# A change to a kernel

A Trainium2 kernel in Tile for eight cores. Each change is traced through the code before it is run; then its result is given, and at the end why.

## The inputs

From the reference program:

~~~python
kernel_name = 'mk_sandwich_d1_jaxref_r4_922294'
~~~

The reference program's inputs, by name, type and shape, before any split over the cores:

~~~text
L0_attn_x: bfloat16 [4, 2048, 256]
L0_attn_w_q: bfloat16 [256, 256]
L0_attn_w_k: bfloat16 [256, 256]
L0_attn_w_v: bfloat16 [256, 256]
L0_attn_w_o: bfloat16 [256, 256]
L0_attn_b_o: bfloat16 [256]
L0_ffn_gate_w: bfloat16 [8, 256]
L0_ffn_gate_b: bfloat16 [8]
L0_ffn_w1: bfloat16 [8, 512, 256]
L0_ffn_b1: bfloat16 [8, 512]
L0_ffn_w3: bfloat16 [8, 512, 256]
L0_ffn_b3: bfloat16 [8, 512]
L0_ffn_w2: bfloat16 [8, 256, 256]
L0_ffn_b2: bfloat16 [8, 256]
L0_ffn_sw1: bfloat16 [512, 256]
L0_ffn_sb1: bfloat16 [512]
L0_ffn_sw3: bfloat16 [512, 256]
L0_ffn_sb3: bfloat16 [512]
L0_ffn_sw2: bfloat16 [256, 256]
L0_ffn_sb2: bfloat16 [256]
~~~

## The kernel

This version passes the check below.

~~~python
from collections import deque
import numpy as np
import concourse.bass as bass
import concourse.tile as tile
from concourse import mybir
from concourse.kernels.custom_comms.mesh import tile_mesh_allgather_device
F32 = mybir.dt.float32
BF = mybir.dt.bfloat16
I32 = mybir.dt.int32
AF = mybir.ActivationFunctionType
OP = mybir.AluOpType
AX = mybir.AxisListType
D = 256
S = 2048
NQ = 1024
NE = 8
BIG = 3.0e38
ALL = [list(range(8))]
def input_shard_spec():
    e = ("core_a", "core_b", "hbm")
    return {
        "L0_attn_x": (("core_a", "core_b"), None, None),
        "L0_ffn_w1": (e, None, None),
        "L0_ffn_w3": (e, None, None),
        "L0_ffn_w2": (e, None, None),
        "L0_ffn_sw1": (e, None),
        "L0_ffn_sw3": (e, None),
        "L0_ffn_sw2": (e, None),
        "L0_ffn_b1": (e, None),
        "L0_ffn_b3": (e, None),
        "L0_ffn_sb1": (e,),
        "L0_ffn_sb3": (e,),
    }
def _key_tok(kt, c):
    p = np.arange(128)
    i = 64 * kt + (p % 64)
    return 2 * i + np.where(p < 64, c, 1 - c)
def _masks():
    m = np.zeros((2, 128, 192), np.float32)
    for c in range(2):
        k = _key_tok(2, c)[:, None]
        t = 2 * (128 + np.arange(64))[None, :] + c
        m[c, :, 0:64] = np.where(k <= t, BIG, 0.0)
        k = _key_tok(1, c)[:, None]
        t = 2 * np.arange(128)[None, :] + c
        m[c, :, 64:192] = np.where((k <= t) | ((k < 196) & (t < 196)), BIG, 0.0)
    return m
def _consts():
    c = np.zeros((128, 133), np.float32)
    c[:, 0:128] = np.eye(128)
    for j in range(4):
        c[32 * j + 16, 129 + j] = 1.0
        c[32 * j + 16, 128] = 1.0
    return c
def kernel(tc, ins, outs):
    nc = tc.nc
    nc_v, nc_s, nc_t, nc_g = nc.vector, nc.scalar, nc.tensor, nc.gpsimd
    x_in = ins["L0_attn_x"]
    out = outs[0]
    pid = nc.partition_id()
    par = pid % 2
    opar = 1 - par
    mask_d = nc.inline_tensor(_masks(), name="mask_c")
    const_d = nc.inline_tensor(_consts(), name="const_c")
    with tc.sbuf_pool(name="w", bufs=1) as wp, tc.sbuf_pool(name="mo", bufs=2) as mp, \
            tc.psum_pool(name="sc", bufs=2) as scp, tc.psum_pool(name="hp", bufs=2) as hp, \
            tc.psum_pool(name="yp", bufs=1) as yp, tc.psum_pool(name="vp", bufs=1) as vp:
        tmpc = tc.sbuf_pool(name="tmp", bufs=1)
        tp = tmpc.__enter__()
        xv = x_in[0].rearrange("(k i two) d -> two i k d", i=64, two=2)
        def load_x(a):
            xk = tp.tile([128, 4, D], BF, name="xk", bufs=4)
            nc.sync.dma_start(xk[0:64], xv[bass.ds(par, 1), :, a:a + 4, :].rearrange("o i k d -> (o i) k d"))
            nc.sync.dma_start(xk[64:128], xv[bass.ds(opar, 1), :, a:a + 4, :].rearrange("o i k d -> (o i) k d"))
            return xk
        cst = wp.tile([128, 133], BF, name="cst")
        nc_g.dma_start(cst[:], const_d[:, :])
        xks = [load_x(0)]
        wn = tp.tile([128, 4, 2, D], BF, name="wn")
        for n, k in ((1, "w_k"), (0, "w_q"), (2, "w_v"), (3, "w_o")):
            nc.scalar.dma_start(wn[:, n], ins["L0_attn_" + k].rearrange("(a p) d -> p a d", p=128))
        en = tp.tile([128, 2, 4, D], BF, name="en")
        bcol = tp.tile([128, 2, 4, 1], BF, name="bcol")
        e2 = tp.tile([128, 2, D], BF, name="e2")
        sn = tp.tile([32, 2, 2, D], BF, name="sn")
        scol = tp.tile([32, 2, 2, 1], BF, name="scol")
        s2 = tp.tile([32, D], BF, name="s2")
        for n in range(2):
            k = ("1", "3")[n]
            ev_ = ins["L0_ffn_w" + k][0].rearrange("(a p two) d -> p two a d", p=128, two=2)
            nc.sync.dma_start(en[:, n].rearrange("p (q a) d -> p q a d", q=2), ev_)
        for n in range(2):
            k = ("1", "3")[n]
            bv_ = ins["L0_ffn_b" + k][0].rearrange("(a p two) -> p two a", p=128, two=2)
            nc.sync.dma_start(bcol[:, n].rearrange("p (q a) o -> p q a o", q=2), bv_[:, :, :, None])
            nc.sync.dma_start(sn[:, n], ins["L0_ffn_sw" + k].rearrange("(p two) d -> p two d", two=2))
            nc.sync.dma_start(scol[:, n], ins["L0_ffn_sb" + k].rearrange("(p two) -> p two", two=2)[:, :, None])
        nc.sync.dma_start(e2[:], ins["L0_ffn_w2"][0].rearrange("(a p) f -> p a f", p=128))
        nc.sync.dma_start(s2[:], ins["L0_ffn_sw2"][:, :])
        for a in (4, 8, 12):
            xks.append(load_x(a))
        xo = wp.tile([128, 8, D], BF, name="xo")
        xq = x_in[0].rearrange("(k i two) d -> two i k d", i=128, two=2)
        nc.sync.dma_start(xo[:], xq[bass.ds(par, 1)].rearrange("o i k d -> (o i) k d"))
        kone = wp.tile([128, 1], F32, name="kone")
        nc_v.tensor_copy(kone[:], cst[:, 128:129])
        msk = wp.tile([128, 192], BF, name="msk")
        nc_g.dma_start(msk[:], mask_d[bass.ds(par, 1), :, :].rearrange("o p f -> (o p) f"))
        ident = cst[:, 0:128]
        sel4 = cst[:, 129:133]
        gn = wp.tile([8, D], BF, name="gn")
        nc_g.dma_start(gn[:], ins["L0_ffn_gate_w"][:, :])
        gb = wp.tile([128, 8], F32, name="gb")
        nc_g.dma_start(gb[:], ins["L0_ffn_gate_b"][None, :].to_broadcast([128, 8]))
        b2n = wp.tile([9, D], BF, name="b2n")
        nc_g.dma_start(b2n[0:8], ins["L0_ffn_b2"][:, :])
        nc_g.dma_start(b2n[8:9], ins["L0_ffn_sb2"][None, :])
        def hb(shape, dt, name):
            return hp.tile(shape, dt, name=name, tag="h")
        def big(shape, dt, name):
            return scp.tile(shape, dt, name=name, tag="sc")
        ev = [0]
        inloop = [False]
        def evac(o, i, bias=None):
            ev[0] += 1
            if ev[0] % 2 == 0:
                if bias is None:
                    nc_s.copy(o, i)
                else:
                    nc_s.activation(o, i, AF.Identity, bias=bias)
            else:
                if bias is None:
                    nc_v.tensor_copy(o, i)
                else:
                    nc_v.tensor_scalar(o, i, bias, None, OP.add)
        def rstd(v, n, tagp):
            y = mp.tile([128, n], F32, name=tagp + "y")
            ve = mp.tile([128, n], F32, name=tagp + "ve")
            t = mp.tile([128, n], F32, name=tagp + "t")
            nc_v.tensor_scalar(ve[:], v, 1e-5, None, OP.add)
            nc_v.tensor_scalar(y[:].bitcast(I32), ve[:].bitcast(I32), -0.5, 1597463007.0, OP.mult, OP.add)
            for _ in range(2):
                nc_v.scalar_tensor_tensor(t[:], y[:], -0.5, y[:], OP.mult, OP.mult)
                nc_v.tensor_tensor(t[:], t[:], ve[:], OP.mult)
                nc_v.scalar_tensor_tensor(y[:], t[:], 1.5, y[:], OP.add, OP.mult)
            return y
        def stats(srcs, tagp):
            n = len(srcs)
            bs = mp.tile([128, n, 6], F32, name=tagp + "bs")
            mv = mp.tile([128, n, 2], F32, name=tagp + "mv")
            for i, s_ in enumerate(srcs):
                nc_v.bn_stats(bs[:, i, :], s_)
                nc_v.bn_aggr(mv[:, i, :], bs[:, i, :])
            return mv, rstd(mv[:, :, 1], n, tagp)
        wqk = tp.tile([128, 2, 2, 512], BF, name="wqk")
        nc_g.memset(wqk[:], 0.0)
        wv = tp.tile([128, 2, D], BF, name="wv")
        wo = wp.tile([128, 4, D], BF, name="wo")
        won = tp.tile([128, 2, 16, 32], BF, name="won")
        nc_g.memset(won[:], 0.0)
        KT = wp.tile([128, 4, S], BF, name="KT")
        QT = wp.tile([128, 4, NQ], BF, name="QT")
        V = wp.tile([128, 16, 16, 32], BF, name="V")
        nc_g.memset(V[:, :, :, 16:32], 0.0)
        nc_g.memset(V[:, :, :, 16:17], 1.0)
        def prep_attn():
            for n in (1, 0, 2):
                ps = big([128, 2, 2, 128], BF, "wtp")
                for dk in range(2):
                    for a in range(2):
                        nc_t.transpose(ps[:, dk, a, :], wn[:, n, a, 128 * dk:128 * dk + 128], ident)
                if n < 2:
                    evac(wqk[:, n].rearrange("p k (h m) -> p k h m", m=32)[:, :, :, 0:16],
                         ps[:].rearrange("p k a (h m) -> p k (a h) m", m=16))
                else:
                    evac(wv[:].rearrange("p a f -> p (a f)"), ps[:].rearrange("p k a f -> p (k a f)"))
        def prep_wo():
            nc_v.tensor_copy(won[:, :, :, 0:16], wn[:, 3].rearrange("p a (h m) -> p a h m", m=16))
            for b in range(2):
                ps = hb([128, 2, 2, 128], BF, "wtp2")
                for g in range(2):
                    for a in range(2):
                        nc_t.transpose(ps[:, g, a, :], won[:, a].rearrange("p h m -> p (h m)")[:, 128 * (2 * b + g):128 * (2 * b + g) + 128], ident)
                evac(wo[:, 2 * b:2 * b + 2].rearrange("p g o -> p (g o)"), ps[:].rearrange("p g a o -> p (g a o)"))
            nc.sync.dma_start(wo[16:17, 0, :], ins["L0_attn_b_o"][None, :])
        def stage(a):
            xk = xks[a]
            mv, rs = stats([xk[:, i, :] for i in range(4)], "l1")
            xl = tp.tile([128, 4, D], BF, name="xl", bufs=2)
            for i in range(4):
                eng = nc_v if a == 0 or i % 2 else nc_g
                eng.tensor_scalar(xl[:, i], xk[:, i], mv[:, i, 0:1], rs[:, i:i + 1], OP.subtract, OP.mult)
            yield
            xT = tp.tile([128, 2, 512], BF, name="xT", bufs=2)
            ps = big([128, 2, 4, 128], BF, "xtp")
            for i in range(4):
                for dk in range(2):
                    nc_t.transpose(ps[:, dk, i, :], xl[:, i, 128 * dk:128 * dk + 128], ident)
            evac(xT[:].rearrange("p k f -> p (k f)"), ps[:].rearrange("p k u f -> p (k u f)"))
            yield
            c0 = 512 * a
            xq_ = [xT[:, dk].rearrange("p (k f) -> p k f", f=128)[:, :, 0:64] for dk in range(2)]
            for g in range(0, 4, 2):
                ps = big([128, 2, 512], F32, "kps")
                for w in range(2):
                    for dk in range(2):
                        nc_t.matmul(ps[:, w], wqk[:, 1, dk, 128 * (g + w):128 * (g + w) + 128], xT[:, dk], start=dk == 0, stop=dk == 1)
                evac(KT[:, g:g + 2, c0:c0 + 512], ps[:], kone[:, 0:1])
                yield
            ps = big([128, 4, 256], F32, "qps")
            for g in range(4):
                for dk in range(2):
                    nc_t.matmul(ps[:, g], wqk[:, 0, dk, 128 * g:128 * g + 128], xq_[dk], start=dk == 0, stop=dk == 1)
            evac(QT[:, :, 256 * a:256 * a + 256], ps[:])
            yield
            ps = big([128, 4, D], F32, "vps")
            for w in range(4):
                for dk in range(2):
                    nc_t.matmul(ps[:, w], xT[:, dk, 128 * w:128 * w + 128], wv[:, dk], start=dk == 0, stop=dk == 1)
            evac(V[:, 4 * a:4 * a + 4, :, 0:16], ps[:].rearrange("p w (h m) -> p w h m", m=16))
            yield
        WC = 2880
        mine = wp.tile([128, WC], BF, name="mine")
        wall = wp.tile([128, 8, WC], BF, name="wall")
        wsh = wp.tile([128, 2, 2, 2, 256], BF, name="wsh")
        gT = wp.tile([128, 2, 8], BF, name="gT")
        def prep_experts():
            ec0 = tp.tile([128, 2, 4], F32, name="ec0")
            nc_v.tensor_copy(ec0[:], en[:, :, :, 0])
            for n in range(2):
                for t in range(4):
                    (nc_g if t % 2 else nc_v).tensor_scalar(en[:, n, t], en[:, n, t], ec0[:, n, t:t + 1], None, OP.subtract)
            nc_v.tensor_copy(en[:, :, :, 0:1], bcol[:])
            sc0 = tp.tile([32, 2, 2], F32, name="sc0")
            nc_v.tensor_copy(sc0[:], sn[:, :, :, 0])
            for n in range(2):
                for q in range(2):
                    nc_g.tensor_scalar(sn[:, n, q], sn[:, n, q], sc0[:, n, q:q + 1], None, OP.subtract)
            nc_v.tensor_copy(sn[:, :, :, 0:1], scol[:])
            yield
            for n in range(2):
                for dk in range(2):
                    ps = hb([128, 4, 128], BF, "etp")
                    for t in range(4):
                        nc_t.transpose(ps[:, t], en[:, n, t, 128 * dk:128 * dk + 128], ident)
                    evac(mine[:, 1024 * n + 512 * dk:1024 * n + 512 * dk + 512], ps[:].rearrange("p t f -> p (t f)"))
                    yield
            ps = hb([128, 2, 2, 128], BF, "etp2")
            for fk in range(2):
                for a in range(2):
                    nc_t.transpose(ps[:, fk, a], e2[:, a, 128 * fk:128 * fk + 128], ident)
            evac(mine[:, 2048:2560], ps[:].rearrange("p k a f -> p (k a f)"))
            yield
            ps = hb([128, 320], BF, "etp3")
            for n in range(2):
                for dk in range(2):
                    for q in range(2):
                        o_ = 128 * n + 64 * dk + 32 * q
                        nc_t.transpose(ps[:, o_:o_ + 32], sn[:, n, q, 128 * dk:128 * dk + 128], ident[0:32, 0:32])
            for fk in range(2):
                nc_t.transpose(ps[:, 256 + 32 * fk:256 + 32 * fk + 32], s2[:, 128 * fk:128 * fk + 128], ident[0:32, 0:32])
            evac(mine[:, 2560:2880], ps[:])
            yield
            tile_mesh_allgather_device(tc, wall[:], mine[:], "R p f -> S p R f", replica_groups=ALL)
        def prep_rest():
            ps = hb([128, 2, 8], BF, "gtp")
            for dk in range(2):
                nc_t.transpose(ps[:, dk], gn[:, 128 * dk:128 * dk + 128], ident[0:8, 0:8])
            nc_v.tensor_copy(gT[:], ps[:])
            for n in range(2):
                for dk in range(2):
                    for q in range(2):
                        o_ = 2560 + 128 * n + 64 * dk + 32 * q
                        nc_g.tensor_copy(wsh[:, n, dk, q].rearrange("p (r f) -> p r f", f=32), wall[:, :, o_:o_ + 32])
        def w13(e, n, dk, par_, half):
            if e < 8:
                o_ = 1024 * n + 512 * dk + 256 * par_ + 128 * half
                return wall[:, e, o_:o_ + 128]
            return wsh[:, n, dk, par_, 128 * half:128 * half + 128]
        def w2(e, fk):
            if e < 8:
                return wall[:, e, 2048 + 256 * fk:2048 + 256 * fk + 256]
            return wall[:, :, 2816 + 32 * fk:2816 + 32 * fk + 32]
        cw_d = nc.dram_tensor("cw_d", [4, 8, 256], BF)
        def post(c, ctx):
            q0, nq, T = 256 * c, 256, 2
            tail = c == 3
            at = hb([128, T, D], F32, "at")
            for t in range(T):
                for hg in range(4):
                    nc_t.matmul(at[:, t], ctx[hg][:, 128 * t:128 * t + 128], wo[:, hg], start=hg == 0, stop=hg == 3)
            mv, rs = stats([at[:, t] for t in range(T)], "l2")
            x1 = mp.tile([128, T, D], F32, name="x1")
            for t in range(T):
                nc_v.tensor_scalar(x1[:, t], at[:, t], mv[:, t, 0:1], rs[:, t:t + 1], OP.subtract, OP.mult)
            yield
            nc_v.tensor_tensor(x1[:], x1[:], xo[:, q0 // 128:q0 // 128 + T], OP.add)
            yield
            mv, rs = stats([x1[:, t] for t in range(T)], "l3")
            xt = mp.tile([128, T, D], BF, name="xt")
            for t in range(T):
                nc_v.tensor_scalar(xt[:, t], x1[:, t], mv[:, t, 0:1], rs[:, t:t + 1], OP.subtract, OP.mult)
            yield
            xtT = mp.tile([128, 2, nq], BF, name="xtT")
            ps = hb([128, 2, T, 128], BF, "xtps")
            for t in range(T):
                for dk in range(2):
                    nc_t.transpose(ps[:, dk, t], xt[:, t, 128 * dk:128 * dk + 128], ident)
            nc_v.tensor_copy(xtT[:].rearrange("p k f -> p (k f)"), ps[:].rearrange("p k t f -> p (k t f)"))
            yield
            lg = hb([128, T, 8], F32, "lg")
            for t in range(T):
                for dk in range(2):
                    nc_t.matmul(lg[:, t], xtT[:, dk, 128 * t:128 * t + 128], gT[:, dk], start=dk == 0, stop=dk == 1)
            nc_g.memset(xtT[0:1, 0, :], 1.0)
            late_ = {}
            moeq.append(moe(c, x1, xtT, late_))
            mx = mp.tile([128, T, 1], F32, name="mx")
            pr = mp.tile([128, T, 8], F32, name="pr")
            bi = mp.tile([128, T, 8], F32, name="bi")
            m8 = mp.tile([128, T, 8], F32, name="m8")
            su = mp.tile([128, T, 1], F32, name="su")
            cwb = mp.tile([128, T, 9], BF, name="cwb")
            nc_g.memset(cwb[:, :, 8:9], 1.0)
            nc_v.tensor_reduce(out=mx[:, :, 0], in_=lg[:], axis=AX.X, op=OP.max)
            nc_v.tensor_tensor(pr[:], lg[:], mx[:].to_broadcast([128, T, 8]), OP.subtract)
            nc_s.activation(pr[:], pr[:], AF.Exp)
            nc_v.tensor_reduce(out=su[:, :, 0], in_=pr[:], axis=AX.X, op=OP.add)
            nc_v.reciprocal(su[:], su[:])
            nc_v.tensor_tensor(pr[:], pr[:], su[:].to_broadcast([128, T, 8]), OP.mult)
            nc_v.tensor_tensor(bi[:], pr[:], gb[:, None, :].to_broadcast([128, T, 8]), OP.add)
            for t in range(T):
                nc_v.max(m8[:, t], bi[:, t])
            nc_v.tensor_tensor(bi[:], bi[:], m8[:, :, 1:2].to_broadcast([128, T, 8]), OP.is_ge)
            nc_v.tensor_tensor(cwb[:, :, 0:8], bi[:], pr[:], OP.mult)
            yield
            cwT = mp.tile([9, nq], BF, name="cwT")
            ps = hb([9, T, 128], BF, "cwt")
            for t in range(T):
                nc_t.transpose(ps[:, t], cwb[:, t], ident)
            nc_v.tensor_copy(cwT[:], ps[:].rearrange("p t f -> p (t f)"))
            cwB = mp.tile([128, 8, nq], BF, name="cwB")
            cwH = mp.tile([8, nq], BF, name="cwH")
            nc_v.tensor_scalar(cwH[:], cwT[0:8, :], 0.5, None, OP.mult)
            nc.sync.dma_start(cw_d[c], cwH[:])
            nc.sync.dma_start(cwB[:], cw_d[c:c + 1].to_broadcast([128, 8, nq]))
            yield
            late_.update(cwT=cwT, cwB=cwB)
        def moe(c, x1, xtT, late_):
            q0, nq, T = 256 * c, 256, 2
            tail = c == 3
            y = yp.tile([128, T, D], F32, name="y", tag="y")
            def down(e, a_, last):
                for t in range(T):
                    for fk in range(2):
                        nc_t.matmul(y[:, t], a_[:, fk, 128 * t:128 * t + 128], w2(e, fk),
                                    start=e == 8 and t == 0 and fk == 0, stop=last and fk == 1 and t == 1)
                    if e == 0:
                        nc_t.matmul(y[:, t], late_["cwT"][:, 128 * t:128 * t + 128], b2n[:], start=False, stop=False)
            P_ = {}
            def front(n, e, half):
                if half == 0:
                    P_[e] = mp.tile([128, 2, 2, nq], BF, name="pe", bufs=3)
                if tail and n % 3:
                    hh = big([128, 2, 2, nq], F32, "hh")
                    h3, h1 = hh[:, 0], hh[:, 1]
                else:
                    h3, h1 = hb([128, 2, nq], F32, "h3")[:], hb([128, 2, nq], F32, "h1")[:]
                for q in range(2):
                    for dk in range(2):
                        nc_t.matmul(h3[:, q], w13(e, 1, dk, q, half), xtT[:, dk], start=dk == 0, stop=dk == 1)
                for q in range(2):
                    for dk in range(2):
                        nc_t.matmul(h1[:, q], w13(e, 0, dk, q, half), xtT[:, dk], start=dk == 0, stop=dk == 1)
                hs = mp.tile([128, 2, nq], BF, name="hs", bufs=3)
                if inloop[0]:
                    nc_v.tensor_copy(hs[:], h3)
                else:
                    nc_s.copy(hs[:], h3)
                nc_v.tensor_tensor(P_[e][:, :, half], h1, hs[:], OP.mult)
            def mid(e):
                pe = P_[e]
                nc_v.tensor_scalar(pe[:], pe[:], 7.0, None, OP.min)
                nc_v.tensor_scalar(pe[:, 1], pe[:, 1], -7.0, 1.0, OP.max, OP.add)
                nc_g.tensor_tensor(pe[:, 1], pe[:, 0], pe[:, 1], OP.mult)
            TH = {}
            def tanh(e):
                TH[e] = mp.tile([128, 2, nq], BF, name="th", bufs=3)
                nc_s.activation(TH[e][:], P_[e][:, 0], AF.Tanh, scale=0.851)
            def gate(e):
                run_hooks()
                while "cwB" not in late_:
                    step(postq)
                th = TH[e]
                if e < 8 and tail:
                    nc_v.scalar_tensor_tensor(th[:], th[:], 1.0, late_["cwB"][:, e:e + 1, :].to_broadcast([128, 2, nq]), OP.add, OP.mult)
                else:
                    nc_v.tensor_scalar(th[:], th[:], 1.0, 0.5 if e == 8 else None, OP.add, OP.mult if e == 8 else OP.bypass)
                    if e < 8:
                        nc_g.tensor_tensor(th[:], th[:], late_["cwB"][:, e:e + 1, :].to_broadcast([128, 2, nq]), OP.mult)
                return th
            def act(e, th):
                aa = mp.tile([128, 2, nq], BF, name="aa", bufs=3)
                nc_v.tensor_tensor(aa[:], th[:], P_[e][:, 1], OP.mult)
                return aa
            order = (8, 0, 1, 2, 3, 4, 5, 6, 7)
            th = None
            dq = []
            for n, e in enumerate(order):
                p = order[n - 1] if n else None
                front(2 * n, e, 0)
                if n:
                    th = gate(p)
                if dq:
                    down(*dq.pop(0), False)
                yield
                front(2 * n + 1, e, 1)
                if n:
                    dq.append((p, act(p, th)))
                mid(e)
                hooks.append((tanh, e))
                yield
            th = gate(7)
            down(*dq.pop(0), False)
            if not tail:
                yield
            aa = act(7, th)
            if not tail:
                yield
            down(7, aa, True)
            mv, rs = stats([y[:, t] for t in range(T)], "l4")
            ln = mp.tile([128, T, D], F32, name="ln", bufs=1)
            for t in range(T):
                nc_v.tensor_scalar(ln[:, t], y[:, t], mv[:, t, 0:1], rs[:, t:t + 1], OP.subtract, OP.mult)
            ot = mp.tile([128, T, D], BF, name="ot", bufs=1)
            (nc_v if tail else nc_g).tensor_tensor(ot[:], ln[:], x1[:], OP.add)
            rx = rxp.tile([128, 8, T, D], BF, name="rx")
            tile_mesh_allgather_device(tc, rx[:], ot[:], "R p t f -> S p R t f", replica_groups=ALL)
            for b in range(4):
                for z in range(2):
                    ov = out[b].rearrange("(k p two) d -> two p k d", p=128, two=2)[z]
                    nc.sync.dma_start(ov[:, T * c:T * c + T], rx[:, 2 * b + z])
            yield
        slots = []
        for c in range(4):
            c0 = len(slots)
            if c == 0:
                slots.append((c, None, [(hg, 2, 128, 128, 128 * hg) for hg in range(4)]))
                slots.append((c, None, [(hg, 3, 192, 64, 64 * hg) for hg in range(4)]))
            for hg in range(4):
                for k in range(2 * c):
                    slots.append((c, hg, [(hg, 2 * k, 0, 256, 0), (hg, 2 * k + 1, 0, 256, 256)]))
                if c == 0:
                    slots.append((c, hg, [(hg, 0, 0, 256, 0), (hg, 1, 0, 256, 256)]))
                else:
                    slots.append((c, hg, [(hg, 4 * c, 0, 256, 256), (hg, 4 * c + 3, 192, 64, 0), (hg, 4 * c + 1, 64, 192, 64)]))
            if c > 0:
                slots.insert(c0 + 2, (c, None, [(hg, 4 * c + 2, 128, 128, 128 * hg) for hg in range(4)]))
        def mtt(ap, m):
            nc_v.tensor_tensor(ap, ap, m, OP.min)
        def mask(P, c, hg, blocks):
            if hg is None:
                w_ = blocks[0][3]
                for b in range(2):
                    v = P[:, b, 0:4 * w_].rearrange("p (g f) -> p g f", f=w_)[:, :, 0:64]
                    mtt(v, msk[:, None, 0:64].to_broadcast([128, 4, 64]))
            elif c == 0:
                mtt(P[:, :, 256:384], msk[:, None, 64:192].to_broadcast([128, 2, 128]))
            elif blocks[0][1] == 4 * c:
                mtt(P[:, :, 256:320], msk[:, None, 0:64].to_broadcast([128, 2, 64]))
                mtt(P[:, :, 0:128].rearrange("p b (g f) -> p b g f", f=64),
                    msk[:, None, None, 0:64].to_broadcast([128, 2, 2, 64]))
        pvt = [None]
        ctxs = {}
        edge = {}
        def pv(c, hg, blocks, Ps):
            todo = [(b_, Ps) for b_ in blocks]
            first = blocks[0][1] == 0
            last = c == 0 or blocks[0][1] == 4 * c
            if first:
                pvt[0] = vp.tile([128, 256], F32, name="pv", tag="pv")
            if last:
                todo += [(b_, P_) for b_, P_ in edge[c] if b_[0] == hg]
            t = pvt[0]
            for n, ((_, kt, lo, w_, off), P_) in enumerate(todo):
                for j in range(4):
                    nc_t.matmul(t[32 * j:32 * j + 32, lo:256], V[:, kt, 4 * hg + j, :], P_[j // 2][:, j % 2, off:off + w_],
                                start=kt == 0, stop=last and n == len(todo) - 1)
            if last:
                cs = mp.tile([128, 256], BF, name="cs", bufs=6)
                nc_v.tensor_copy(cs[:], t[:])
                late.setdefault(c, []).append(cs)
                if hg == 3:
                    postq.append(after(c, late[c] if c < 3 else late[c][3:]))
                elif c == 3 and hg == 2:
                    postq.append(norm(c, late[c][0:3], 2))
        def norm(c, css, pairs):
            n = len(css)
            st_ = hb([128, 4, 2, 4], F32, "st")
            for k, cs in enumerate(css):
                for t in range(2):
                    nc_t.matmul(st_[:, k, t], cs[:, 128 * t:128 * t + 128], sel4, start=True, stop=True)
            rt = mp.tile([128, 4, 2, 4, 1], F32, name="rt")
            nc_v.reciprocal(rt[:, 0:n, :, :, 0], st_[:, 0:n])
            rx_ = mp.tile([128, 4, 2, 128], BF, name="rx_", bufs=1)
            (nc_g if n > 1 else nc_v).tensor_copy(rx_[:, 0:n].rearrange("p k t (j m) -> p (k t j) m", m=32),
                                                  rt[:, 0:n].rearrange("p k t j o -> p (k t j) o").to_broadcast([128, 8 * n, 32]))
            yield
            for k0 in range(0, n, 2):
                m = min(2, n - k0)
                sb = hb([128, 2, 256], F32, "sb")
                for k in range(m):
                    for t in range(2):
                        nc_t.matmul(sb[:, k, 128 * t:128 * t + 128], rx_[:, k0 + k, t], ident, start=True, stop=True)
                for k in range(m):
                    cn = mp.tile([128, 256], BF, name=f"cn{len(ctxs.setdefault(c, []))}")
                    nc_v.tensor_tensor(cn[:], css[k0 + k][:], sb[:, k], OP.mult)
                    ctxs[c].append(cn)
                yield
        def after(c, css):
            yield from norm(c, css, 2)
            yield from post(c, ctxs[c])
        late = {}
        hooks = []
        def run_hooks():
            while hooks:
                f, e = hooks.pop(0)
                f(e)
        postq, moeq = deque(), deque()
        def step(q, n=1):
            while n > 0 and q:
                if next(q[0], StopIteration) is StopIteration:
                    q.popleft()
                else:
                    n -= 1
            return n
        prep_attn()
        for _ in stage(0):
            pass
        xp = prep_experts()
        next(xp)
        for a in range(1, 4):
            for _ in stage(a):
                next(xp, None)
        for _ in xp:
            pass
        prep_wo()
        tmpc.__exit__(None, None, None)
        ppc = tc.sbuf_pool(name="pp", bufs=8, reuse_waits="tile")
        ppool = ppc.__enter__()
        rxc = tc.sbuf_pool(name="rx", bufs=2, reuse_waits="tile")
        rxp = rxc.__enter__()
        inloop[0] = True
        man = tc.manual_schedule(engines={mybir.EngineType.PE, mybir.EngineType.DVE, mybir.EngineType.Activation})
        man.__enter__()
        pend = []
        cur = -1
        masks = []
        for i, (c, hg, blocks) in enumerate(slots):
            if c != cur:
                cur = c
                if c == 1:
                    prep_rest()
            Ps = []
            wid = sum(b_[3] for b_ in blocks)
            for h2 in range(2):
                sc = big([128, 2, 512], F32, "sc")
                P = ppool.tile([128, 2, 512], BF, name="P" if hg is not None else "PL", bufs=8 if hg is not None else 4)
                Ps.append(P)
                for g, kt, lo, w_, off in blocks:
                    for b in range(2):
                        j = 2 * h2 + b
                        nc_t.matmul(sc[:, b, off:off + w_], KT[32 * j:32 * j + 32, g, 128 * kt:128 * kt + 128],
                                    QT[32 * j:32 * j + 32, g, 256 * c + lo:256 * c + 256], start=True, stop=True)
                nc_s.activation(P[:, :, 0:wid], sc[:, :, 0:wid], AF.Exp, scale=0.25)
                if h2 == 0:
                    run_hooks()
            if len(pend) >= 2:
                pv(*pend.pop(0))
            if hg is None:
                edge.setdefault(c, []).extend((b_, Ps) for b_ in blocks)
            else:
                pend.append((c, hg, blocks, Ps))
            for m_ in masks:
                mask(*m_)
            masks = [(P, c, hg, blocks) for P in Ps]
            busy = bool(moeq)
            step(moeq)
            if postq and (i % 2 or not busy):
                step(postq)
        inloop[0] = False
        for m_ in masks:
            mask(*m_)
        for p_ in pend:
            pv(*p_)
            step(postq)
            step(moeq)
        while postq:
            step(postq)
            step(moeq)
        step(moeq, 1000)
        man.__exit__(None, None, None)
        rxc.__exit__(None, None, None)
        ppc.__exit__(None, None, None)
~~~

## The check

Each version is built for the chip and then run in the instruction-level simulator with its race detector on. The run must end, and the outputs must be finite and agree with the reference within bounds. A version can fail by a data race, a semaphore race, a deadlock, NaN or inf, wrong values, a read of memory that it has not written, or a refusal by the build. The simulator fills memory that was never written with NaN and refuses most reads of bytes that still belong to an earlier tile. Tile gives a tile its slot at its first write; tiles of one tag take their slots in the order in which the code first writes them, while other ready work may be reordered; a deadlock over slots is found when the kernel is built.

## Change 1, to the kernel above

~~~diff
--- before.py
+++ after.py
@@ -15,6 +15,7 @@
 NQ = 1024
 NE = 8
 BIG = 3.0e38
+QK_LIMIT = 57600.0
 ALL = [list(range(8))]
 def input_shard_spec():
     e = ("core_a", "core_b", "hbm")
@@ -45,12 +46,22 @@
         t = 2 * np.arange(128)[None, :] + c
         m[c, :, 64:192] = np.where((k <= t) | ((k < 196) & (t < 196)), BIG, 0.0)
     return m
+def _amasks():
+    m = np.zeros((2, 2, 2, 128, 512), np.float32)
+    for c in range(2):
+        k = np.concatenate([_key_tok(kt, c) for kt in range(4)])[None, :]
+        for t in range(2):
+            q = 2 * (128 * t + np.arange(128))[:, None] + c
+            m[c, 0, t] = np.where((k <= q) | ((k < 196) & (q < 196)), 0.0, -1e30)
+            m[c, 1, t] = np.where(k <= q, 0.0, -1e30)
+    return m
 def _consts():
-    c = np.zeros((128, 133), np.float32)
+    c = np.zeros((128, 137), np.float32)
     c[:, 0:128] = np.eye(128)
     for j in range(4):
         c[32 * j + 16, 129 + j] = 1.0
         c[32 * j + 16, 128] = 1.0
+        c[32 * j:32 * j + 16, 133 + j] = 1.0
     return c
 def kernel(tc, ins, outs):
     nc = tc.nc
@@ -61,6 +72,7 @@
     par = pid % 2
     opar = 1 - par
     mask_d = nc.inline_tensor(_masks(), name="mask_c")
+    amask_d = nc.inline_tensor(_amasks(), name="amask_c")
     const_d = nc.inline_tensor(_consts(), name="const_c")
     with tc.sbuf_pool(name="w", bufs=1) as wp, tc.sbuf_pool(name="mo", bufs=2) as mp, \
             tc.psum_pool(name="sc", bufs=2) as scp, tc.psum_pool(name="hp", bufs=2) as hp, \
@@ -73,7 +85,7 @@
             nc.sync.dma_start(xk[0:64], xv[bass.ds(par, 1), :, a:a + 4, :].rearrange("o i k d -> (o i) k d"))
             nc.sync.dma_start(xk[64:128], xv[bass.ds(opar, 1), :, a:a + 4, :].rearrange("o i k d -> (o i) k d"))
             return xk
-        cst = wp.tile([128, 133], BF, name="cst")
+        cst = wp.tile([128, 137], BF, name="cst")
         nc_g.dma_start(cst[:], const_d[:, :])
         xks = [load_x(0)]
         wn = tp.tile([128, 4, 2, D], BF, name="wn")
@@ -108,6 +120,7 @@
         nc_g.dma_start(msk[:], mask_d[bass.ds(par, 1), :, :].rearrange("o p f -> (o p) f"))
         ident = cst[:, 0:128]
         sel4 = cst[:, 129:133]
+        blk4 = cst[:, 133:137]
         gn = wp.tile([8, D], BF, name="gn")
         nc_g.dma_start(gn[:], ins["L0_ffn_gate_w"][:, :])
         gb = wp.tile([128, 8], F32, name="gb")
@@ -219,6 +232,70 @@
                     nc_t.matmul(ps[:, w], xT[:, dk, 128 * w:128 * w + 128], wv[:, dk], start=dk == 0, stop=dk == 1)
             evac(V[:, 4 * a:4 * a + 4, :, 0:16], ps[:].rearrange("p w (h m) -> p w h m", m=16))
             yield
+        kq = wp.tile([128, 4, 2, 16], F32, name="kq")
+        ones = wp.tile([16, 1], BF, name="ones")
+        nc_v.memset(ones[:], 1.0)
+        flags = wp.tile([1, 2], I32, name="flags")
+        def norms(a):
+            sq = tp.tile([128, 4, 768], BF, name="sq")
+            k_, q_ = KT[:, :, 512 * a:512 * a + 512], QT[:, :, 256 * a:256 * a + 256]
+            nc_g.tensor_tensor(sq[:, :, 0:512], k_, k_, OP.mult)
+            nc_g.tensor_tensor(sq[:, :, 512:768], q_, q_, OP.mult)
+            yield
+            ps = hb([128, 6, 16], F32, "nrm")
+            for t in range(6):
+                for g in range(4):
+                    nc_t.matmul(ps[:, t, 4 * g:4 * g + 4], sq[:, g, 128 * t:128 * t + 128], blk4, start=True, stop=True)
+            nc_v.tensor_reduce(out=kq[:, a, 0], in_=ps[:, 0:4].rearrange("p t h -> p h t"), axis=AX.X, op=OP.max)
+            nc_v.tensor_reduce(out=kq[:, a, 1], in_=ps[:, 4:6].rearrange("p t h -> p h t"), axis=AX.X, op=OP.max)
+        def unsafe(n, a):
+            kb = mp.tile([128, 2, 16], BF, name="kb")
+            nc_v.tensor_reduce(out=kb[:], in_=kq[:, 0:a].rearrange("p a n h -> p n h a"), axis=AX.X, op=OP.max)
+            ps = hb([16, 2, 128], BF, "kbt")
+            for k in range(2):
+                nc_t.transpose(ps[:, k], kb[:, k], ident)
+            km = mp.tile([16, 2], F32, name="km")
+            nc_v.tensor_reduce(out=km[:], in_=ps[:], axis=AX.X, op=OP.max)
+            kf = mp.tile([16, 1], BF, name="kf")
+            nc_v.tensor_tensor(km[:, 0:1], km[:, 0:1], km[:, 1:2], OP.mult)
+            nc_v.tensor_scalar(kf[:], km[:, 0:1], QK_LIMIT, None, OP.is_gt)
+            ps = hb([1, 1], F32, "kfs")
+            nc_t.matmul(ps[:], kf[:], ones[:], start=True, stop=True)
+            nc_v.tensor_copy(flags[:, n:n + 1], ps[:])
+        def subtract_max(chunks):
+            for c in chunks:
+                for t in range(2):
+                    q0 = 256 * c + 128 * t
+                    am = ppool.tile([128, 512], BF, name="am", tag="P", bufs=8)
+                    nc_g.dma_start(am[:], amask_d[bass.ds(par, 1), min(c, 1), t].rearrange("o p f -> (o p) f"))
+                    mm = mp.tile([128, 16, 4], F32, name="mm", bufs=1)
+                    for g in range(4):
+                        for h2 in range(2):
+                            for s_ in range(c + 1):
+                                sc = big([128, 2, 512], F32, "sc")
+                                for b in range(2):
+                                    j = 2 * h2 + b
+                                    nc_t.matmul(sc[:, b], QT[32 * j:32 * j + 32, g, q0:q0 + 128],
+                                                KT[32 * j:32 * j + 32, g, 512 * s_:512 * s_ + 512], start=True, stop=True)
+                                src = sc
+                                if s_ == c:
+                                    src = ppool.tile([128, 2, 512], BF, name="msc", tag="P", bufs=8)
+                                    nc_v.tensor_tensor(src[:], sc[:], am[:, None, :].to_broadcast([128, 2, 512]), OP.add)
+                                h = 4 * g + 2 * h2
+                                nc_v.tensor_reduce(out=mm[:, h:h + 2, s_], in_=src[:], axis=AX.X, op=OP.max)
+                    nx = mp.tile([128, 16, 1], F32, name="nx", bufs=1)
+                    nc_v.tensor_reduce(out=nx[:, :, 0], in_=mm[:, :, 0:c + 1], axis=AX.X, op=OP.max, negate=True)
+                    nb = ppool.tile([128, 4, 128], BF, name="nb", tag="P", bufs=8)
+                    nc_v.memset(nb[:], 0.0)
+                    nc_v.tensor_copy(nb[:].rearrange("p g (j m) -> p (g j) m", m=32)[:, :, 16:17], nx[:])
+                    ps = hb([128, 4, 128], BF, "nbt")
+                    for g in range(4):
+                        nc_t.transpose(ps[:, g], nb[:, g], ident)
+                    nc_v.tensor_tensor(QT[:, :, q0:q0 + 128], QT[:, :, q0:q0 + 128], ps[:], OP.add)
+        def guard(n, chunks):
+            v = nc.values_load(flags[0:1, n:n + 1], min_val=0, max_val=16)
+            with tc.If(v > 0):
+                subtract_max(chunks)
         WC = 2880
         mine = wp.tile([128, WC], BF, name="mine")
         wall = wp.tile([128, 8, WC], BF, name="wall")
@@ -537,13 +614,22 @@
         prep_attn()
         for _ in stage(0):
             pass
+        nq_ = norms(0)
+        next(nq_)
         xp = prep_experts()
         next(xp)
         for a in range(1, 4):
             for _ in stage(a):
                 next(xp, None)
+            next(nq_, None)
+            if a == 1:
+                unsafe(0, 1)
+            nq_ = norms(a)
+            next(nq_)
         for _ in xp:
             pass
+        next(nq_, None)
+        unsafe(1, 4)
         prep_wo()
         tmpc.__exit__(None, None, None)
         ppc = tc.sbuf_pool(name="pp", bufs=8, reuse_waits="tile")
@@ -551,6 +637,7 @@
         rxc = tc.sbuf_pool(name="rx", bufs=2, reuse_waits="tile")
         rxp = rxc.__enter__()
         inloop[0] = True
+        guard(0, (0,))
         man = tc.manual_schedule(engines={mybir.EngineType.PE, mybir.EngineType.DVE, mybir.EngineType.Activation})
         man.__enter__()
         pend = []
@@ -560,6 +647,10 @@
             if c != cur:
                 cur = c
                 if c == 1:
+                    man.__exit__(None, None, None)
+                    guard(1, (1, 2, 3))
+                    man = tc.manual_schedule(engines={mybir.EngineType.PE, mybir.EngineType.DVE, mybir.EngineType.Activation})
+                    man.__enter__()
                     prep_rest()
             Ps = []
             wid = sum(b_[3] for b_ in blocks)
~~~

### Trace

1. The diff, hunk by hunk.
   - `QK_LIMIT` and `_amasks()` add a constant and a (2,2,2,128,512) DRAM tensor.
   - `_consts` and `cst` grow from 133 to 137 columns, with `blk4` at 133:137.
   - `kq`, `ones` and `flags` are new in pool `w`.
   - `norms` adds `sq` (tmp pool) and an `h` PSUM tile.
   - `unsafe` adds `kb`, `km`, `kf` and two `h` tiles.
   - `subtract_max` uses tag `P` (8 slots), `sc`, `h`, `mm` and `nx`, and updates `QT` in place.
   - `guard` is a runtime `tc.If`.
   - The prologue interleaves norms with stages. The main loop gets `guard(0)` before the manual schedule and `guard(1)` at c = 1, closing and reopening the schedule.

2. Constants. `c[32 * j:32 * j + 16, 133 + j] = 1.0` covers j = 0..3, columns 133..136, inside 137. The DMA copies the whole tensor into `cst`, both [128,137], and is issued from GpSimd. The Trainium skill's DMA page ties a cast during DMA to that path. `blk4` selects rows 0..15 of each 32-row group, which leaves out row 16 of `KT`, where `kone` plants 1.0. Norms therefore exclude the ones row.

3. Is `kq` fully written before it is read? `norms(0)` is advanced once after stage 0, squaring KT 0:512 and QT 0:256.
   - At a = 1, `next(nq_, None)` finishes norms(0), writing `kq[:, 0]`. `unsafe(0, 1)` then reads only `kq[:, 0:1]`. `norms(1)` starts next.
   - At a = 2 norms(1) finishes, and at a = 3 norms(2) finishes.
   - After the experts, `next(nq_, None)` finishes norms(3), and `unsafe(1, 4)` reads 0:4.

   Every slice has its writer. `sq` has one slot, and each old `sq` gets its last matmul before the next multiply. `flags[:, 0]` and `flags[:, 1]` each have a copy before their loads.

4. Operand checks.
   - GpSimd multiplies SBUF only.
   - `ps` [128,6,16] F32 is 384 bytes, one bank. Each matmul writes four columns with start=True and nothing accumulates, so clearing bits elsewhere in the bank is harmless.
   - The two reductions turn [128,4,16] and [128,2,16] views into [128,16], which fits `kq[:, a, n]`.
   - The kb reduce takes p n h a into [128,2,16]. It is a max in bf16, not a sum.
   - The transposes have BF output and BF input. `kbt` takes 512 bytes.
   - `kf` [16,1] with `ones` [16,1] gives [1,1], a count 0..16, matching `max_val=16`.

   All are legal on the printed lines.

5. Space. PSUM remains 4 banks for `sc`, 2 for `h`, 1 for `y` and 1 for `pv`; the new tiles use existing tags. SBUF gains about 0.5 KiB in `w`, 6144 bytes of `sq` in tmp, and under 1 KiB in `mo`. Tmp totals about 40 KiB and pp plus rx about 41 KiB in the same region. With `w` near 103 KiB and `mo` near 47 KiB, the sum is near 191 KiB against about 208 KiB usable. It fits.

6. Does tag `P` deadlock in `guard(0)`? For one t, `am` lives while 4 × 2 = 8 `msc` tiles pass (one per g, h2, at s_ = c), then `nb`. Under a fixed rotation by count, the eighth `msc` would want the slot of `am`, which its own add reads. The pool, however, takes a slot at first write from the free ones. Each `msc` dies at its max reduce, so `am` plus one or two `msc` tiles never exhaust 8 slots. No cycle follows.

7. The same question for `guard(1)`, where older tiles stay live. Slots i = 0,1 are edge slots (`PL`). At i = 2 pend = [hg0], at i = 3 [hg0,hg1], at i = 4 hg0 is popped, and at i = 5 hg1 is popped, leaving [hg2,hg3]. Four `P` tiles are still unread, since their `pv` comes after the If. Four slots remain: `am` takes one and three serve `msc` and `nb`. Each of those is released by an instruction inside the If, so no later `pv` is needed. The next t's `am` waits only on tiles that die inside. The margin is three slots, and it suffices with allocation from free slots.

8. Other tags at that point. No postq entry exists yet, because hg 3 of c = 0 has not been through `pv`; `moeq` is empty too. So no `h` tile is held across the If. The `sc` tiles of c = 0 were all read by their Exp. The `pv` tile of hg1 was copied to `cs`. The pending masks write `P` tiles the If does not touch.

9. Does the If change `QT` at a wrong time? `guard(0)` alters columns 0:256 before any score matmul. `guard(1)` alters 256:1024 after c = 0's matmuls and before c = 1's. Chunk 0 needs only keys 0:512, which `unsafe(0, 1)` covers.

10. Is the subtraction right if taken? `nx` is [128,16,1] with head 4g+j. It goes to `nb` column 32j+16; the transpose puts it on partition 32j+16, where KT holds 1.0 and QT held 0. The score becomes s − max. `amask` row 0 keeps the 196 prefix for c = 0, and row 1 is plain causal with the same relative key and query offsets. Future keys may overflow to inf in Exp; on a chip the min with 0.0 brings them to 0. In the add, `sc` is the one PSUM input, with `am` in SBUF. The Trainium skill's PSUM page allows VectorE at most one PSUM tensor input, so this is met.

11. PSUM hazards inside the If: b = 0 and b = 1 are different row tiles and write `sc[:, 0]` and `sc[:, 1]`, each 2 KiB, so different banks. The Trainium skill's warning about row tiles sharing a bank is not triggered. The next h2 pair has its own `sc` tile.

12. If the flag is 0, the body is skipped and QT is unchanged, so the numbers equal the earlier version's. The limit 57600 means |score| ≤ 240, and 0.25 × 240 = 60, where Exp stays finite in bf16. Both branches give valid attention.

13. Weighing: no certain fault was found. The riskiest new access is the allocation of `msc` under tag `P` in `guard(1)` with four older `P` tiles alive; it is closed by the reduce that frees each `msc` within the block and by slots taken at first write. Residual risk lies in how the builder treats the If between two manual schedules, which no printed line decides. The forecast is a pass.

Verdict before the run: it passes the check (chance of passing: 70 in 100).

### Result

The version deadlocked.

~~~text
concourse.bass_interp.DeadlockException: Deadlock detected!
Tile cwb_4212 (needed by I-4213, InstMemset from kernel.py::401) is waiting for a slot of tag 'cwb' (without tag= or offset=, a tile's tag is its name) of pool 'mo' (bufs=2); all of that tag's slots are held by cwb_2159, cwb_3231.
Tile am_1026 (needed by I-1025, BassTileConditionalBlock from kernel.py::297) is waiting for a slot of tag 'P' of pool 'pp' (bufs=8); only 4 of that tag's slots are held (by P_941, P_948, P_976, P_983), but this control-flow block can't start until as many are free as its body uses.
If the tiles on a line above must be live at the same time, raise bufs= for their tag or give some of them another tag.
Core 0, ins I-1785, InstMatmult from kernel.py::345 deadlocked waiting for instruction I-1777, InstMatmult from kernel.py::293 to start in instruction I-1785
Core 0, ins I-1786, InstMatmult from kernel.py::345 deadlocked waiting for instruction I-1777, InstMatmult from kernel.py::293 to start in instruction I-1786
Core 0, ins I-1786, InstMatmult from kernel.py::345 deadlocked waiting for instruction I-1785, InstMatmult from kernel.py::345 to start in instruction I-1786
Core 0, ins I-1787, InstTensorCopy from kernel.py::346 deadlocked waiting for instruction I-1786, InstMatmult from kernel.py::345 to complete in instruction I-1787
Core 0, ins I-1787, InstTensorCopy from kernel.py::346 deadlocked waiting for instruction I-1785, InstMatmult from kernel.py::345 to complete in instruction I-1787
Core 0, ins I-1787, InstTensorCopy from kernel.py::346 deadlocked waiting for instruction I-1777, InstMatmult from kernel.py::293 to start in instruction I-1787
Core 0, ins I-1798, InstMatmult from kernel.py::664 deadlocked waiting for instruction I-1119, InstTensorTensor from kernel.py::294 to complete in instruction I-1798
Core 0, ins I-1798, InstMatmult from kernel.py::664 deadlocked waiting for instruction I-1213, InstTensorTensor from kernel.py::294 to complete in instruction I-1798
[cut]
~~~

## Trying a fix

The second `Tile` line names `am_1026`, wanted by the conditional block from line 297, the `with tc.If(v > 0)` of `guard`. The block cannot start until tag `P` has as many free slots as its body uses, while `P_941`, `P_948`, `P_976` and `P_983` hold 4 of 8. At i = 6, `pend` holds hg2 and hg3 of c = 0, two `P` tiles each. Their `pv` matmuls stand after `guard(1, (1, 2, 3))`, in the reopened manual schedule behind score matmuls that read the `QT` the block writes, so block and releases wait on each other. Step 7 counted these four, but took three spare slots as enough; the change's `tag="P", bufs=8` on `am`, `msc` and `nb` set it off. The `cwb_4212` line is likely a consequence, as are the waits of lines 345, 346 and 664; the message is cut. The block needs slots that no unread `P` tile holds. Separate tags supply them and leave the `pv` order alone, unlike draining `pend` early.

~~~diff
--- before.py
+++ after.py
@@ -267,5 +267,5 @@
                 for t in range(2):
                     q0 = 256 * c + 128 * t
-                    am = ppool.tile([128, 512], BF, name="am", tag="P", bufs=8)
+                    am = ppool.tile([128, 512], BF, name="am", bufs=1)
                     nc_g.dma_start(am[:], amask_d[bass.ds(par, 1), min(c, 1), t].rearrange("o p f -> (o p) f"))
                     mm = mp.tile([128, 16, 4], F32, name="mm", bufs=1)
@@ -280,5 +280,5 @@
                                 src = sc
                                 if s_ == c:
-                                    src = ppool.tile([128, 2, 512], BF, name="msc", tag="P", bufs=8)
+                                    src = ppool.tile([128, 2, 512], BF, name="msc", bufs=2)
                                     nc_v.tensor_tensor(src[:], sc[:], am[:, None, :].to_broadcast([128, 2, 512]), OP.add)
                                 h = 4 * g + 2 * h2
@@ -286,5 +286,5 @@
                     nx = mp.tile([128, 16, 1], F32, name="nx", bufs=1)
                     nc_v.tensor_reduce(out=nx[:, :, 0], in_=mm[:, :, 0:c + 1], axis=AX.X, op=OP.max, negate=True)
-                    nb = ppool.tile([128, 4, 128], BF, name="nb", tag="P", bufs=8)
+                    nb = ppool.tile([128, 4, 128], BF, name="nb", bufs=1)
                     nc_v.memset(nb[:], 0.0)
                     nc_v.tensor_copy(nb[:].rearrange("p g (j m) -> p (g j) m", m=32)[:, :, 16:17], nx[:])
~~~

Only the two guard bodies use the new tags, so no tile whose reader follows the If can hold their slots. Inside a body each tile's last reader precedes the next first write it blocks. The `sc` and `h` slots are free by then. The cost is 1 + 4 + 1 = 6 KiB, about 197 KiB in all against about 208 usable. A fault hidden behind the deadlock, around the If and the reopened schedule, remains the main risk. Chance of passing: 80 in 100.

The patched version passed the check.

The pass confirms that the second guard's block starts once its body takes no `P` slot. It was not run on a chip, and the result does not show whether either body was taken. The patch cures the fault and keeps the whole change. It gives up 6 KiB and, with one `am` slot, the loading of the next mask while the current one is in use. The three lines were tested together, so no single one is proven necessary. Both guards share them, and no other place needs mending.

## Why change 1 failed

A Tile `If` is scheduled as a discrete unit, and the message adds that all the slots its body uses must be free before it starts. The message does not print that number for this body, only that the free ones were too few. Before the change no conditional block stood between a score tile's Exp and its `pv`. Each new `P` tile then waited only for an older tile whose last reader was traced earlier, so two entries in `pend` did no harm.

On a chip. The build stops while the instructions are being ordered, so no program exists and nothing reaches a chip.

The trace in hindsight. Step 7 went wrong. It counted the live tiles correctly, then said "The margin is three slots, and it suffices with allocation from free slots". That assumed tiles inside the If take and return slots one by one while the block runs. The bare code places `guard(1, (1, 2, 3))` before the `pv` calls of the pending entries; the rule that the slots must be free at the start came with the message.

Step 6 used the same reasoning for `guard(0)`; there no `P` tile is live, and the message names only the later block's wait. Step 13 named the right access and closed it with the reduce that frees each `msc`, which cannot help a block that has not started. Its remark that no printed line decides how the builder treats the If held, since the rule came with the message. The patched version keeps the order of `guard` and `pv` and both schedules and passes, so neither was a fault in itself.

To carry over. When a Tile `If` body allocates from a tag, compare the slots its body uses with those free before the block starts, counting tiles whose last reader is traced after the block; a release inside the body cannot help a block that has not started.
